# Retimed stage lags in the slot pipeline of the ternary feed-forward block

A Trainium2 kernel in raw Bass, reviewed for correctness before it was run.

## The reference

~~~python
import numpy as np
import jax
import jax.numpy as jnp
def _softmax(x, axis=-1):
    return jax.nn.softmax(x, axis=axis)
def _gelu(x):
    return jax.nn.gelu(x, approximate=True)
def _silu(x):
    return jax.nn.silu(x)
def _sigmoid(x):
    return jax.nn.sigmoid(x)
def _layernorm(x, axis=-1, eps=1e-05):
    m = jnp.mean(x, axis=axis, keepdims=True)
    v = jnp.var(x, axis=axis, keepdims=True)
    return (x - m) / jnp.sqrt(v + eps)
def _scatter_add(tgt, idx, src, axis=0):
    return tgt.at[idx].add(src)
def _segment_sum(src, seg, n):
    return jax.ops.segment_sum(src, seg, n)
kernel_name = 'mk_xattn_ffn_d2_seqx_r4_804a04'
def setup_inputs(seed: int=0):
    np.random.seed(seed)
    _w = jnp.asarray
    def _rec_inputs():
        import jax
        import jax.numpy as jnp
        _rk = jax.random.key(seed)
        x = -0.0002928 + 1 * jax.random.normal(jax.random.fold_in(_rk, 1), (4, 512, 256), jnp.float32)
        _lenS = 512 - jax.random.randint(jax.random.fold_in(_rk, 7), (4,), 0, max(1, 512 // 4) + 1, jnp.int32)
        _lenS2 = 512 - jax.random.randint(jax.random.fold_in(_rk, 8), (4,), 0, max(1, 512 // 4) + 1, jnp.int32)
        _ctx_1024P = jax.random.normal(jax.random.fold_in(_rk, 11), (4, 16, 256), jnp.float32)
        _ctx_1024c = jax.random.dirichlet(jax.random.fold_in(_rk, 511), 0.3 * jnp.ones((16,), jnp.float32), (4, 512))
        _ctx_1024t = jnp.einsum('bsk,bkd->bsd', _ctx_1024c, _ctx_1024P)
        _ctx_1024t = _ctx_1024t * jax.lax.rsqrt(jnp.mean(jnp.square(_ctx_1024t)) + 1e-12) * 0.953939
        ctx_1024 = -1.39393e-06 + 0.999914 * (_ctx_1024t + 0.3 * jax.random.normal(jax.random.fold_in(_rk, 611), (4, 512, 256), jnp.float32))
        _validS = jnp.arange(512)[None, :] < _lenS[:, None]
        _validS2 = jnp.arange(512)[None, :] < _lenS2[:, None]
        _causal = jnp.tril(jnp.ones((512, 512), dtype=bool))
        mask_Bx16xSxS2_ff0 = jnp.where(jnp.ones((4, 16, 512, 512), dtype=bool), 0.0, -1000000000.0).astype(jnp.float32)
        return (x, ctx_1024, mask_Bx16xSxS2_ff0)
    x, ctx_1024, mask_Bx16xSxS2_ff0 = _rec_inputs()
    def _L0_xattn_setup():
        import jax, jax.numpy as jnp
        import numpy as np
        B, S, D = (2, 512, 256)
        H = 16
        DH = D // H
        LAMBDA_INIT = 0.8
        EPS = 1e-05
        SCALE = 1.0 / np.sqrt(DH)
        key = jax.random.key(seed)
        ks = jax.random.split(key, 13)
        inp = {'query': jax.random.normal(ks[0], (B, S, D), jnp.float32), 'key': jax.random.normal(ks[1], (B, S, D), jnp.float32), 'value': jax.random.normal(ks[2], (B, S, D), jnp.float32), 'attn_mask': jnp.zeros((B, H, S, S), jnp.float32), 'W_q': jax.random.normal(ks[3], (D, 2 * DH * H), jnp.float32) * 0.02, 'W_k': jax.random.normal(ks[4], (D, 2 * DH * H), jnp.float32) * 0.02, 'W_v': jax.random.normal(ks[5], (D, DH * H), jnp.float32) * 0.02, 'W_o': jax.random.normal(ks[6], (DH * H, D), jnp.float32) * 0.02, 'lambda_q1': jax.random.normal(ks[7], (H, DH), jnp.float32) * 0.1, 'lambda_k1': jax.random.normal(ks[8], (H, DH), jnp.float32) * 0.1, 'lambda_q2': jax.random.normal(ks[9], (H, DH), jnp.float32) * 0.1, 'lambda_k2': jax.random.normal(ks[10], (H, DH), jnp.float32) * 0.1, 'rms_scale': jnp.ones((DH,), jnp.float32)}
        return inp
    _L0_xattn_all = _L0_xattn_setup()
    _L0_xattn_in = {k: v for k, v in _L0_xattn_all.items() if k in ('W_q', 'W_k', 'W_v', 'W_o', 'lambda_q1', 'lambda_k1', 'lambda_q2', 'lambda_k2', 'rms_scale')}
    del _L0_xattn_all
    def _L0_ffn_setup():
        import jax, jax.numpy as jnp
        import numpy as np
        D_MODEL = 256
        D_FF = 1024
        N_EXPERTS = 8
        INIT_SCALE = 0.1
        def _trunc_normal(key, shape, std):
            return std * jax.random.truncated_normal(key, -2.0, 2.0, shape, dtype=jnp.float32)
        key = jax.random.key(seed)
        ks = jax.random.split(key, 5)
        x = jax.random.normal(ks[0], (4, 256, D_MODEL), dtype=jnp.float32)
        router_W = _trunc_normal(ks[1], (D_MODEL, N_EXPERTS), INIT_SCALE / np.sqrt(D_MODEL))
        router_b = jnp.zeros((N_EXPERTS,), dtype=jnp.float32)
        W1 = _trunc_normal(ks[2], (N_EXPERTS, D_MODEL, D_FF), INIT_SCALE / np.sqrt(D_MODEL))
        b1 = jnp.zeros((N_EXPERTS, D_FF), dtype=jnp.float32)
        W2 = _trunc_normal(ks[3], (N_EXPERTS, D_FF, D_MODEL), INIT_SCALE / np.sqrt(D_FF))
        b2 = jnp.zeros((N_EXPERTS, D_MODEL), dtype=jnp.float32)
        return {'x': x, 'router_W': router_W, 'router_b': router_b, 'W1': W1, 'b1': b1, 'W2': W2, 'b2': b2}
    _L0_ffn_all = _L0_ffn_setup()
    _L0_ffn_in = {k: v for k, v in _L0_ffn_all.items() if k in ('router_W', 'router_b', 'W1', 'b1', 'W2', 'b2')}
    del _L0_ffn_all
    def _L1_xattn_setup():
        import jax, jax.numpy as jnp
        import numpy as np
        DIM = 256
        H = 16
        D = 64
        INNER = H * D
        EPS = 1e-05
        def layernorm(x, w, b):
            mu = jnp.mean(x, axis=-1, keepdims=True)
            var = jnp.var(x, axis=-1, keepdims=True)
            return (x - mu) * jax.lax.rsqrt(var + EPS) * w + b
        key = jax.random.key(seed)
        ks = jax.random.split(key, 8)
        B, N, S = (4, 64, 2048)
        s = 1.0 / np.sqrt(DIM)
        return {'latents': jax.random.normal(ks[0], (B, N, DIM), jnp.float32), 'context': jax.random.normal(ks[1], (B, S, DIM), jnp.float32), 'ln_l_w': jnp.ones((DIM,), jnp.float32), 'ln_l_b': jnp.zeros((DIM,), jnp.float32), 'ln_c_w': jnp.ones((DIM,), jnp.float32), 'ln_c_b': jnp.zeros((DIM,), jnp.float32), 'Wq': jax.random.normal(ks[2], (DIM, INNER), jnp.float32) * s, 'Wkv': jax.random.normal(ks[3], (DIM, 2 * INNER), jnp.float32) * s, 'Wo': jax.random.normal(ks[4], (INNER, DIM), jnp.float32) * (1.0 / np.sqrt(INNER)), 'bo': jnp.zeros((DIM,), jnp.float32)}
    _L1_xattn_all = _L1_xattn_setup()
    _L1_xattn_in = {k: v for k, v in _L1_xattn_all.items() if k in ('ln_l_w', 'ln_l_b', 'ln_c_w', 'ln_c_b', 'Wq', 'Wkv', 'Wo', 'bo')}
    del _L1_xattn_all
    def _L1_ffn_setup():
        import jax, jax.numpy as jnp
        import numpy as np
        B, S, D_MODEL, D_HIDDEN = (4, 512, 256, 1024)
        def act_quant(x):
            scale = 127.0 / jnp.clip(jnp.max(jnp.abs(x), axis=-1, keepdims=True), 1e-05)
            return jnp.clip(jnp.round(x * scale), -128, 127) / scale
        def weight_quant(w):
            scale = 1.0 / jnp.clip(jnp.mean(jnp.abs(w)), 1e-05)
            return jnp.clip(jnp.round(w * scale), -1, 1) / scale
        def bit_linear(x, w):
            xq = x + jax.lax.stop_gradient(act_quant(x) - x)
            wq = w + jax.lax.stop_gradient(weight_quant(w) - w)
            return jnp.einsum('bsd,hd->bsh', xq, wq)
        def depthwise_conv1d(x_bcl, w, b):
            y = jax.lax.conv_general_dilated(x_bcl, w, window_strides=(1,), padding=[(1, 1)], dimension_numbers=('NCH', 'OIH', 'NCH'), feature_group_count=x_bcl.shape[1])
            return y + b[None, :, None]
        key = jax.random.key(seed)
        ks = jax.random.split(key, 5)
        lim1 = 1.0 / np.sqrt(D_MODEL)
        lim2 = 1.0 / np.sqrt(D_HIDDEN)
        limc = 1.0 / np.sqrt(3.0)
        return {'x': jax.random.normal(ks[0], (B, S, D_MODEL), dtype=jnp.float32), 'w1': jax.random.uniform(ks[1], (D_HIDDEN, D_MODEL), jnp.float32, -lim1, lim1), 'conv_w': jax.random.uniform(ks[2], (D_HIDDEN, 1, 3), jnp.float32, -limc, limc), 'conv_b': jax.random.uniform(ks[3], (D_HIDDEN,), jnp.float32, -limc, limc), 'w2': jax.random.uniform(ks[4], (D_MODEL, D_HIDDEN), jnp.float32, -lim2, lim2)}
    _L1_ffn_all = _L1_ffn_setup()
    _L1_ffn_in = {k: v for k, v in _L1_ffn_all.items() if k in ('w1', 'conv_w', 'conv_b', 'w2')}
    del _L1_ffn_all
    return {'x': x, 'ctx_1024': ctx_1024, 'mask_Bx16xSxS2_ff0': mask_Bx16xSxS2_ff0, 'L0_xattn_W_q': _L0_xattn_in['W_q'], 'L0_xattn_W_k': _L0_xattn_in['W_k'], 'L0_xattn_W_v': _L0_xattn_in['W_v'], 'L0_xattn_W_o': _L0_xattn_in['W_o'], 'L0_xattn_lambda_q1': _L0_xattn_in['lambda_q1'], 'L0_xattn_lambda_k1': _L0_xattn_in['lambda_k1'], 'L0_xattn_lambda_q2': _L0_xattn_in['lambda_q2'], 'L0_xattn_lambda_k2': _L0_xattn_in['lambda_k2'], 'L0_xattn_rms_scale': _L0_xattn_in['rms_scale'], 'L0_ffn_router_W': _L0_ffn_in['router_W'], 'L0_ffn_router_b': _L0_ffn_in['router_b'], 'L0_ffn_W1': _L0_ffn_in['W1'], 'L0_ffn_b1': _L0_ffn_in['b1'], 'L0_ffn_W2': _L0_ffn_in['W2'], 'L0_ffn_b2': _L0_ffn_in['b2'], 'L1_xattn_ln_l_w': _L1_xattn_in['ln_l_w'], 'L1_xattn_ln_l_b': _L1_xattn_in['ln_l_b'], 'L1_xattn_ln_c_w': _L1_xattn_in['ln_c_w'], 'L1_xattn_ln_c_b': _L1_xattn_in['ln_c_b'], 'L1_xattn_Wq': _L1_xattn_in['Wq'], 'L1_xattn_Wkv': _L1_xattn_in['Wkv'], 'L1_xattn_Wo': _L1_xattn_in['Wo'], 'L1_xattn_bo': _L1_xattn_in['bo'], 'L1_ffn_w1': _L1_ffn_in['w1'], 'L1_ffn_conv_w': _L1_ffn_in['conv_w'], 'L1_ffn_conv_b': _L1_ffn_in['conv_b'], 'L1_ffn_w2': _L1_ffn_in['w2']}
def reference(x, ctx_1024, mask_Bx16xSxS2_ff0, L0_xattn_W_q, L0_xattn_W_k, L0_xattn_W_v, L0_xattn_W_o, L0_xattn_lambda_q1, L0_xattn_lambda_k1, L0_xattn_lambda_q2, L0_xattn_lambda_k2, L0_xattn_rms_scale, L0_ffn_router_W, L0_ffn_router_b, L0_ffn_W1, L0_ffn_b1, L0_ffn_W2, L0_ffn_b2, L1_xattn_ln_l_w, L1_xattn_ln_l_b, L1_xattn_ln_c_w, L1_xattn_ln_c_b, L1_xattn_Wq, L1_xattn_Wkv, L1_xattn_Wo, L1_xattn_bo, L1_ffn_w1, L1_ffn_conv_w, L1_ffn_conv_b, L1_ffn_w2):
    import jax
    import jax.numpy as jnp
    def _L0_xattn_ref(query, key, value, attn_mask, W_q, W_k, W_v, W_o, lambda_q1, lambda_k1, lambda_q2, lambda_k2, rms_scale):
        import jax, jax.numpy as jnp
        import numpy as np
        B, S, D = (2, 512, 256)
        H = 16
        DH = D // H
        LAMBDA_INIT = 0.8
        EPS = 1e-05
        SCALE = 1.0 / np.sqrt(DH)
        b, s, _ = value.shape
        q = (query @ W_q).reshape(b, s, H, 2 * DH).transpose(0, 2, 1, 3)
        k = (key @ W_k).reshape(b, s, H, 2 * DH).transpose(0, 2, 1, 3)
        v = (value @ W_v).reshape(b, s, H, DH).transpose(0, 2, 1, 3)
        q1, q2 = (q[..., :DH], q[..., DH:])
        k1, k2 = (k[..., :DH], k[..., DH:])
        lam = jnp.exp(jnp.sum(lambda_q1 * lambda_k1, -1)) - jnp.exp(jnp.sum(lambda_q2 * lambda_k2, -1)) + LAMBDA_INIT
        lam = lam[None, :, None, None]
        s1 = jnp.einsum('bhqd,bhkd->bhqk', q1, k1) * SCALE + attn_mask
        s2 = jnp.einsum('bhqd,bhkd->bhqk', q2, k2) * SCALE + attn_mask
        attn = jax.nn.softmax(s1, axis=-1) - lam * jax.nn.softmax(s2, axis=-1)
        out = jnp.einsum('bhqk,bhkd->bhqd', attn, v)
        rms = jnp.sqrt(jnp.mean(out * out, axis=-1, keepdims=True) + EPS)
        out = out / rms * rms_scale
        out = out * (1.0 - LAMBDA_INIT)
        out = out.transpose(0, 2, 1, 3).reshape(b, s, H * DH)
        return out @ W_o
    def _L0_ffn_ref(x, router_W, router_b, W1, b1, W2, b2):
        import jax, jax.numpy as jnp
        import numpy as np
        D_MODEL = 256
        D_FF = 1024
        N_EXPERTS = 8
        INIT_SCALE = 0.1
        def _trunc_normal(key, shape, std):
            return std * jax.random.truncated_normal(key, -2.0, 2.0, shape, dtype=jnp.float32)
        logits = jnp.einsum('bsd,de->bse', x.astype(jnp.float32), router_W) + router_b
        probs = jax.nn.softmax(logits, axis=-1)
        top1 = jnp.argmax(probs, axis=-1)
        mask = jax.nn.one_hot(top1, N_EXPERTS, dtype=x.dtype)
        gates = mask * probs.astype(x.dtype)
        h = jax.nn.relu(jnp.einsum('bsd,edf->besf', x, W1) + b1[:, None, :])
        y = jnp.einsum('besf,efd->besd', h, W2) + b2[:, None, :]
        out = jnp.einsum('bse,besd->bsd', gates, y)
        return out
    def _L1_xattn_ref(latents, context, ln_l_w, ln_l_b, ln_c_w, ln_c_b, Wq, Wkv, Wo, bo):
        import jax, jax.numpy as jnp
        import numpy as np
        DIM = 256
        H = 16
        D = 64
        INNER = H * D
        EPS = 1e-05
        def layernorm(x, w, b):
            mu = jnp.mean(x, axis=-1, keepdims=True)
            var = jnp.var(x, axis=-1, keepdims=True)
            return (x - mu) * jax.lax.rsqrt(var + EPS) * w + b
        b, n, _ = latents.shape
        s = context.shape[1]
        lat = layernorm(latents, ln_l_w, ln_l_b)
        ctx = layernorm(context, ln_c_w, ln_c_b)
        q = (lat @ Wq).reshape(b, n, H, D).transpose(0, 2, 1, 3)
        kv = ctx @ Wkv
        k, v = jnp.split(kv, 2, axis=-1)
        k = k.reshape(b, s, H, D).transpose(0, 2, 1, 3)
        v = v.reshape(b, s, H, D).transpose(0, 2, 1, 3)
        scale = D ** (-0.5)
        attn = jnp.einsum('bhnd,bhsd->bhns', q, k) * scale
        attn = jnp.clip(attn, -11.0, 11.0)
        attn = jax.nn.softmax(attn, axis=-1)
        out = jnp.einsum('bhns,bhsd->bhnd', attn, v)
        out = out.transpose(0, 2, 1, 3).reshape(b, n, INNER)
        return out @ Wo + bo
    def _L1_ffn_ref(x, w1, conv_w, conv_b, w2):
        import jax, jax.numpy as jnp
        import numpy as np
        B, S, D_MODEL, D_HIDDEN = (4, 512, 256, 1024)
        def act_quant(x):
            scale = 127.0 / jnp.clip(jnp.max(jnp.abs(x), axis=-1, keepdims=True), 1e-05)
            return jnp.clip(jnp.round(x * scale), -128, 127) / scale
        def weight_quant(w):
            scale = 1.0 / jnp.clip(jnp.mean(jnp.abs(w)), 1e-05)
            return jnp.clip(jnp.round(w * scale), -1, 1) / scale
        def bit_linear(x, w):
            xq = x + jax.lax.stop_gradient(act_quant(x) - x)
            wq = w + jax.lax.stop_gradient(weight_quant(w) - w)
            return jnp.einsum('bsd,hd->bsh', xq, wq)
        def depthwise_conv1d(x_bcl, w, b):
            y = jax.lax.conv_general_dilated(x_bcl, w, window_strides=(1,), padding=[(1, 1)], dimension_numbers=('NCH', 'OIH', 'NCH'), feature_group_count=x_bcl.shape[1])
            return y + b[None, :, None]
        h = bit_linear(x, w1)
        h = depthwise_conv1d(h.transpose(0, 2, 1), conv_w, conv_b)
        h = h.transpose(0, 2, 1)
        h = jax.nn.silu(h)
        return bit_linear(h, w2)
    x = x + _L0_xattn_ref(_layernorm(x, axis=-1), ctx_1024, ctx_1024, mask_Bx16xSxS2_ff0, L0_xattn_W_q, L0_xattn_W_k, L0_xattn_W_v, L0_xattn_W_o, L0_xattn_lambda_q1, L0_xattn_lambda_k1, L0_xattn_lambda_q2, L0_xattn_lambda_k2, L0_xattn_rms_scale)
    x = x + _L0_ffn_ref(_layernorm(x, axis=-1), L0_ffn_router_W, L0_ffn_router_b, L0_ffn_W1, L0_ffn_b1, L0_ffn_W2, L0_ffn_b2)
    x = x + _L1_xattn_ref(_layernorm(x, axis=-1), ctx_1024, L1_xattn_ln_l_w, L1_xattn_ln_l_b, L1_xattn_ln_c_w, L1_xattn_ln_c_b, L1_xattn_Wq, L1_xattn_Wkv, L1_xattn_Wo, L1_xattn_bo)
    x = x + _L1_ffn_ref(_layernorm(x, axis=-1), L1_ffn_w1, L1_ffn_conv_w, L1_ffn_conv_b, L1_ffn_w2)
    return x
_drawn_inputs = setup_inputs
def setup_inputs(seed=0):
    import zlib
    import numpy as np
    out = dict(_drawn_inputs(seed))
    spreads = {'L0_xattn_rms_scale': (1.0, 0.6),
     'L0_ffn_router_b': (0.0, 0.586),
     'L0_ffn_b1': (0.0, 0.8),
     'L0_ffn_b2': (0.0, 0.592),
     'L1_xattn_ln_l_w': (1.0, 0.2),
     'L1_xattn_ln_l_b': (0.0, 0.516),
     'L1_xattn_ln_c_w': (1.0, 0.2),
     'L1_xattn_ln_c_b': (0.0, 0.1),
     'L1_xattn_bo': (0.0, 0.1)}
    factors = {'L0_xattn_W_q': 3.519,
     'L0_xattn_W_k': 3.495,
     'L0_xattn_lambda_q1': 8.0,
     'L0_xattn_lambda_k1': 8.0,
     'L0_xattn_lambda_q2': 8.0,
     'L0_xattn_lambda_k2': 8.0,
     'L0_ffn_router_W': 5.455,
     'L0_ffn_W1': 8.0,
     'L0_ffn_W2': 8.0}
    for name, (base, spread) in spreads.items():
        noise = np.random.default_rng([zlib.crc32(name.encode()), seed]).standard_normal(out[name].shape)
        drawn = base * np.exp(spread * noise) if base else spread * noise
        out[name] = jnp.asarray(drawn.astype(out[name].dtype))
    for name, factor in factors.items():
        out[name] = (out[name] * factor).astype(out[name].dtype)
    return out
~~~

## The kernel before

This version passed the check below.

Parts that the change does not touch are left out, as marked.

~~~python
from contextlib import ExitStack
import numpy as np
import concourse.bass as bass
from concourse import mybir
F32 = mybir.dt.float32
BF16 = mybir.dt.bfloat16
I32 = mybir.dt.int32
ALU = mybir.AluOpType
ACT = mybir.ActivationFunctionType
AX = mybir.AxisListType
P = 128
BATCH, SEQ, DIM = 4, 512, 256
TOK_TILES = SEQ // P
ALL_TILES = BATCH * TOK_TILES
DK = DIM // P
EPS = 1e-5
DH = 16
HEADS = 16
MAPS = 2
FEATS = HEADS * MAPS * DH
FEAT_TILES = FEATS // P
MAPS_PER_TILE = P // DH
LAMBDA_INIT = 0.8
# ... lines 24 to 52 left out
def diff_attention(nc, ctx_outer, T, A):
    with ExitStack() as ctx:
        def sb(name, shape, dt=F32):
            return ctx.enter_context(nc.sbuf_tensor("a_" + name, shape, dt))
        def sem(name):
            return ctx_outer.enter_context(nc.semaphore("a_" + name))
        psum = [ctx.enter_context(nc.psum_tensor(f"a_bank{i}", [P, 512], F32)) for i in range(8)]
        score_ps, turn_ps, value_ps, job_ps = psum[0:4], psum[4:6], psum[6], psum[7]
        x_res, ident = T["x_res"], T["ident"]
        HALF = TOK_TILES // 2
        SCALE = 1.0 / float(np.sqrt(DH))
        PARTS = 3
# ... lines 65 to 98 left out
        q_parts_d = nc.dram_tensor("a_q_parts", (BATCH, PARTS, FEATS, SEQ), BF16, kind="Internal").ap()
        k_parts_d = nc.dram_tensor("a_k_parts", (BATCH, PARTS, FEATS, SEQ), BF16, kind="Internal").ap()
# ... lines 101 to 104 left out
        S = {n: sem(n) for n in names}
        pack_in = [sem(f"pack_in{f}") for f in range(FEAT_TILES)]
        START_BANKS = score_ps + turn_ps
        UNITS = HEADS * TOK_TILES
        COEF, COMBINE, TURN, COPY, VALUES, COPY_VALUES, TURN_OUT, GATHER = 5, 6, 11, 11, 16, 16, 18, 18
        OUT_SQUARES, OUT_ROOT, OUT_NORM, NEXT_XN = 14, 15, 16, 28
        PLAN = [(2, "qk", 6, 0), (5, "qk", 7, 0), (12, "v", 0, 0), (14, "v", 1, 0),
# ... lines 112 to 114 left out
        START = [("in", 0), ("in", 1), ("qk", 0), ("in", 2), ("in", 3), ("qk", 1)]
        FIRST_PLAN = [(0, "qk", 2, 0), (3, "qk", 3, 0), (6, "qk", 4, 0), (9, "qk", 5, 0), (12, "v", 0, 0), (14, "v", 1, 0),
                      (18, "qk", 6, 0), (21, "qk", 7, 0)] + [p for p in PLAN if p[3] > 0]
        ZERO_SLOTS = 26
        COPY_JOB, SPLIT_JOB, THIRD_JOB, WRITE_JOB, TAIL = 0, 1, 2, 3, 32
# ... lines 120 to 148 left out
        with nc.Block() as block:
# ... lines 150 to 347 left out
            def _(act):
                def copy_product(kind, i, c, bank=job_ps):
# ... lines 350 to 352 left out
                    elif kind == "qk":
                        act.wait_ge(S["qk_mm"], c * 8 + i + 1)
                        if not (isinstance(c, int) and c == 0 and i < 2):
                            act.wait_ge(S[f"parts_written{i % 2}"], (c * 4 + i // 2) * 16)
                        act.activation(part[:, i % 2, 0, :], bank[:, :], ACT.Copy, scale=SCALE if i % 2 else 1.0).then_inc(S["part1"], 1)
                    elif kind == "v":
                        act.wait_ge(S["v_mm"], c * 2 + i + 1)
# ... lines 360 to 403 left out
            def _(dve):
# ... lines 405 to 431 left out
                def split(i, c, bank=job_ps):
                    dve.wait_ge(S["part1"], c * 8 + i + 1)
                    if not (isinstance(c, int) and c == 0 and i < 1):
                        dve.wait_ge(S["part3"], c * 8 + i)
                    dve.scalar_tensor_tensor(out=rest[:, :], in0=bank[:, :], scalar=SCALE if i % 2 else 1.0,
                                             in1=part[:, i % 2, 0, :], op0=ALU.mult, op1=ALU.subtract).then_inc(S["rest_ready"], 1)
                normalise_x(0)
# ... lines 439 to 568 left out
DVE_A = HEADS + HEADS + 1 + 1 + 2
EXPERTS = 8
FF = 1024
FF_TILES = FF // P
SLOT_TILES = 24
FETCHED_TILES = SLOT_TILES + 2
# ... lines 575 to 591 left out
def experts(nc, ctx_outer, T, A):
    with ExitStack() as ctx:
        def sb(name, shape, dt=F32):
            return ctx.enter_context(nc.sbuf_tensor("b_" + name, shape, dt))
        def sem(name):
            return ctx_outer.enter_context(nc.semaphore("b_" + name))
        psum = [ctx.enter_context(nc.psum_tensor(f"b_bank{i}", [P, 512], F32)) for i in range(8)]
# ... lines 599 to 639 left out
        y_slots_d = T["y_sorted"] = nc.dram_tensor("b_y_sorted", (SLOT_TILES * P, DIM), F32, kind="Internal").ap()
# ... lines 641 to 644 left out
        S = {n: sem(n) for n in names}
        EB, NTILE = EXPERTS, ALL_TILES
# ... lines 647 to 879 left out
HD = 64
INNER = HEADS * HD
PAIRS = HEADS // 2
CLIP = 11.0
def cross_attention(nc, ctx_outer, T, A):
    with ExitStack() as ctx:
        def sb(name, shape, dt=F32):
            return ctx.enter_context(nc.sbuf_tensor("c_" + name, shape, dt))
        def sem(name):
            return ctx_outer.enter_context(nc.semaphore("c_" + name))
        score_ps = ctx.enter_context(nc.psum_tensor("c_scores", [P, 4, 512], F32))
        value_ps = ctx.enter_context(nc.psum_tensor("c_values", [P, 2, 512], F32))
        sum_ps = ctx.enter_context(nc.psum_tensor("c_sums", [P, 2, 512], F32))
        x_res, ident = T["x_res"], T["ident"]
        SCALE = HD ** -0.5
        LOW, HIGH = float(np.exp(-CLIP)), float(np.exp(CLIP))
# ... lines 896 to 920 left out
        S = {n: sem(n) for n in names}
        gathered = [sem(f"gathered{g}") for g in range(BATCH)]
        EARLY_JOBS = [("ctx", 0, "a"), ("ctx", 1, "a")] + [("k", f, "a") for f in range(PAIRS)]
        JOBS = EARLY_JOBS + [("v", f, "a") for f in range(8)] + [("lat", 0, "d"), ("lat", 1, "d")] + [("q", f, "ad") for f in range(PAIRS)]
        JOB_AT = {(kind, f): j for j, (kind, f, _) in enumerate(JOBS)}
        def copied(engine, upto):
            return sum(engine in e for _, _, e in JOBS[:upto])
        ACT_JOBS, DVE_JOBS, N_JOBS = copied("a", len(JOBS)), copied("d", len(JOBS)), len(JOBS)
        STEPS = PAIRS * TOK_TILES
        NORMED = PAIRS + 2
# ... lines 931 to 937 left out
        with nc.Block() as block:
# ... lines 939 to 1060 left out
            def _(act):
# ... lines 1062 to 1065 left out
                def copy_job(b, j):
                    kind, f, engines = JOBS[j]
                    if "a" not in engines:
                        return
                    if (kind, f) == ("q", 0):
                        act.wait_ge(S["half_zero"], 1)
                    bank = score_ps[:, j % 4, :]
                    act.wait_ge(S["pro_mm"], b * N_JOBS + j + 1)
                    if kind == "ctx":
                        s = act.activation(ctxT[:, f, :], bank, ACT.Identity, scale=ln_col[:, 2, f:f + 1], bias=ln_col[:, 3, f:f + 1])
                    elif kind == "q":
                        s = act.activation(q_half[0:HD, 2 * f, :], bank[0:HD, :], ACT.Copy, scale=SCALE)
                    elif kind == "k":
                        s = act.copy(kT[:, f, :], bank)
                    else:
                        s = act.copy(v[:, f // 2, (f % 2) * 512:(f % 2 + 1) * 512], bank)
                    s.then_inc(S["pro_act"], 1)
                for j in range(len(EARLY_JOBS)):
                    copy_job(0, j)
                root(0)
                def body(b, first, last):
                    for j in range(len(EARLY_JOBS), N_JOBS):
                        copy_job(b, j)
                        if first and (JOBS[j][0], JOBS[j][1]) == ("v", 2):
                            root(1)
                    for p in range(PAIRS):
                        for k in range(TOK_TILES):
                            n = p * TOK_TILES + k
                            if p >= 2:
                                act.wait_ge(S["values"], b * STEPS + n - 2 * TOK_TILES + 1)
                                if k == 0:
                                    act.wait_ge(S["summed"], b * PAIRS + p - 1)
                            act.wait_ge(S["scores"], b * STEPS + n + 1)
                            act.activation(prob[:, p % 2, k, :, :], score_ps[:, 2 * (k % 2):2 * (k % 2) + 2, :], ACT.Exp).then_inc(S["exp"], 1)
                    if not last:
                        for j in range(len(EARLY_JOBS)):
                            copy_job(b + 1, j)
                over_batches(act, body)
            @block.vector
            def _(dve):
                own = Steps(dve, S["dve_own"])
                def stats_of(i, src):
                    for t in range(ALL_TILES):
                        s = dve.bn_stats(stats[:, t, :], src[:, t, :])
                    own.done(s)
                    own.wait()
                    for t in range(ALL_TILES):
                        s = dve.bn_aggr(moments[:, i, t, :], stats[:, t, :])
                    own.done(s)
                    own.wait()
                    dve.tensor_copy(now[:, 0, i:i + 1], moments[:, i, 0, 0:1]).then_inc(S["stats_ready"], 1)
                def root_of(i):
                    dve.wait_ge(S["std_ready"], i + 1)
                    own.done(dve.reciprocal(rstd[:, i, 1, :], rstd[:, i, 0, :]))
                    own.wait()
                def normalise_input(i, b, out, src):
                    mom = moments[:, i + 1, :, :].rearrange("p (b q) c -> p b (q c)", b=BATCH)
                    rs = rstd[:, i + 1, 1, :].rearrange("p (b q) -> p b q", b=BATCH)
                    own.done(dve.tensor_copy(now[:, i, 0:8], flat(mom[:, one(b), :])))
                    own.done(dve.tensor_copy(now[:, i, 8:12], flat(rs[:, one(b), :])))
                    own.wait()
                    for q in range(TOK_TILES):
                        s = dve.tensor_scalar(out[:, q, :], src(q), now[:, i, 2 * q:2 * q + 1], now[:, i, 8 + q:9 + q], ALU.subtract, ALU.mult)
                    return s
                def ready_ctx(b):
                    dve.wait_ge(S["ctx_in"], b * 16 + 16)
                    normalise_input(1, b, ctx_raw, lambda q: ctx_raw[:, q, :]).then_inc(S["ctx_ready"], 1)
                zv = z1[:, :, :].rearrange("p (b q) d -> p b (q d)", b=BATCH)
                def ready_lat(b):
                    normalise_input(0, b, lat_b, lambda q: flat(zv[:, one(b), q * DIM:(q + 1) * DIM])).then_inc(S["lat_ready"], 1)
                ready_ctx(0)
                for t in range(ALL_TILES):
                    if t % TOK_TILES == 0:
                        dve.wait_ge(gathered[t // TOK_TILES], 16 * TOK_TILES)
                    s = dve.scalar_tensor_tensor(out=x_res[:, t, :], in0=y_tok[:, t, :], scalar=T["gate"][:, t:t + 1], in1=x_res[:, t, :],
                                                 op0=ALU.mult, op1=ALU.add)
                own.done(s)
                own.wait()
                stats_of(0, x_res)
                root_of(0)
                for t in range(ALL_TILES):
                    s = dve.tensor_scalar(z1[:, t, :], x_res[:, t, :], moments[:, 0, t, 0:1], rstd[:, 0, 1, t:t + 1], ALU.subtract, ALU.mult)
                own.done(s)
                own.wait()
                stats_of(1, z1)
                root_of(1)
                ready_lat(0)
                dve.wait_ge(S["ln_in"], 64 * DK)
                dve.wait_ge(S["half_zero"], 1)
                def copy_job(b, j):
                    kind, f, engines = JOBS[j]
                    if "d" not in engines:
                        return
                    bank = score_ps[:, j % 4, :]
                    dve.wait_ge(S["pro_mm"], b * N_JOBS + j + 1)
                    if kind == "lat":
                        s = dve.tensor_scalar(latT[:, f, :], bank, ln_col[:, 0, f:f + 1], ln_col[:, 1, f:f + 1], ALU.mult, ALU.add)
                    else:
                        s = dve.tensor_scalar(q_half[HD:P, 2 * f + 1, :], bank[HD:P, :], SCALE, None, ALU.mult)
                    s.then_inc(S["pro_dve"], 1)
                def normalise(b, g):
                    dve.wait_ge(S["sums"], b * PAIRS + g + 1)
                    own.done(dve.reciprocal(recip[:, :], sum_ps[:, g % 2, :]))
                    own.wait()
                    dve.tensor_tensor(oT[:, g, :], value_ps[:, g % 2, :], recip[:, :], ALU.mult).then_inc(S["normed"], 1)
                    dve.wait_ge(S["normed"], b * NORMED + g + 1)
                xv = x_res[:, :, :].rearrange("p (b q) d -> p b (q d)", b=BATCH)
                def body(b, first, last):
                    for j in range(N_JOBS):
                        copy_job(b, j)
                    if first:
                        dve.wait_ge(S["bo_in"], 16)
                        own.done(dve.tensor_tensor(x_res[:, :, :], x_res[:, :, :], bo[:, :].rearrange("p (a n) -> p a n", a=1)
                                                   .broadcast_to([P, ALL_TILES, DIM]), ALU.add))
                        own.wait()
                    for p in range(PAIRS + 2):
                        for k in range(TOK_TILES):
                            if p < PAIRS:
                                dve.wait_ge(S["exp"], b * STEPS + p * TOK_TILES + k + 1)
                                tile = prob[:, p % 2, k, :, :]
                                dve.tensor_scalar(tile, tile, LOW, HIGH, ALU.max, ALU.min).then_inc(S["clipped"], 1)
                            if k == 1 and p >= 2:
                                normalise(b, p - 2)
                        if p == 1 and not last:
                            ready_ctx(b + 1)
                            ready_lat(b + 1)
                    for h in range(2):
                        dve.wait_ge(S["wo_mm"], 2 * b + h + 1)
                        xq = flat(xv[:, one(b), h * 512:(h + 1) * 512])
                        dve.tensor_tensor(xq, value_ps[:, h, :], xq, ALU.add).then_inc(S["normed"], 1)
                over_batches(dve, own.over_turns(BATCH - 2, 2 + 2 + PAIRS, body))
HID = 1024
HID_TILES = HID // P
ROUND = 1.5 * 2.0 ** 23
QMAX = 127.0
RING = 8
SCALED_RING = 4
def ternary_ffn(nc, ctx_outer, T, A):
    with ExitStack() as ctx:
        def sb(name, shape, dt=F32):
            return ctx.enter_context(nc.sbuf_tensor("d_" + name, shape, dt))
        def sem(name):
            return ctx_outer.enter_context(nc.semaphore("d_" + name))
        wide_ps = [ctx.enter_context(nc.psum_tensor(f"d_wide{i}", [P, 512], F32)) for i in range(6)]
        bf_ps = [ctx.enter_context(nc.psum_tensor(f"d_bf{i}", [P, 1024], BF16)) for i in range(2)]
        x_res, ident = T["x_res"], T["ident"]
        w_tern = sb("w_tern", [P, 2, 2048], BF16)
        w1T = sb("w1T", [P, DK, HID], BF16)
        w2T = sb("w2T", [P, HID_TILES, DIM], BF16)
        ident_b = sb("ident_b", [P, P], BF16)
        ones = sb("ones", [P, P])
        tap_rows = sb("tap_rows", [HID_TILES, 4, P])
        tap_raw = sb("tap_raw", [HID_TILES, P * 3])
        taps = sb("taps", [P, 4, HID_TILES])
        w_sum = sb("w_sum", [P, 2])
        w_inv = sb("w_inv", [P, 2])
        w_scale = sb("w_scale", [P, 2])
        stats = sb("stats", [P, ALL_TILES, 6])
        moments = sb("moments", [P, ALL_TILES, 2])
        rstd = sb("rstd", [P, 2, ALL_TILES])
        tok = sb("tok", [P, 4, ALL_TILES])
        undo = sb("undo", [P, ALL_TILES * P])
        xq_b = sb("xq_b", [P, ALL_TILES, DIM], BF16)
        xqT = sb("xqT", [P, BATCH * DK, SEQ], BF16)
        h_pad = sb("h_pad", [P, RING, SEQ + 2])
        conv = sb("conv", [P, RING, SEQ])
        side = sb("side", [P, RING, SEQ])
        act_h = sb("act_h", [P, BATCH * HID_TILES, SEQ])
        up = sb("up", [P, SEQ])
        w_raw = flat(act_h[:, 24:32, :]).rearrange("p (i n) -> p i n", i=2)
        z = flat(act_h[:, 16:24, :]).rearrange("p (t d) -> p t d", d=DIM)
        spread = flat(act_h[:, 12:16, :]).rearrange("p (t n) -> p t n", n=P)
        top = sb("top", [P, SEQ])
        tok2 = sb("tok2", [P, 4, TOK_TILES])
        spread2 = sb("spread2", [P, TOK_TILES, P])
        scaled = sb("scaled", [P, SCALED_RING, SEQ])
        hq = sb("hq", [P, HID_TILES, SEQ], BF16)
        names = ("w_in taps_in ones_ready pads_zero w_summed w_total tern_ready w_turned wT_ready taps_turned taps_ready "
                 "stats_ready std_ready scales_ready half_scaled spread_ready undo_turned undo_ready xq_ready xq_turned xqT_ready h_mm h_ready centre side_added up_ready scaled_ready "
                 "conv_done silu top_done top_turned spread2_ready up_turned hq_ready y_mm y_added dve_own identb_ready").split()
        S = {n: sem(n) for n in names}
        HALF = ALL_TILES // 2
        AHEAD = 7
        TAP, TOP, TOP_TURN, TOKEN, UP_TURN, UP, SCALE, QUANT, DOWN, ADD = 5, 13, 14, 14, 15, 15, 15, 17, 21, 22
        def over_slots(eng, body):
            for s in range(-AHEAD, HID_TILES):
                body(0, s)
            with eng.Fori(1, BATCH - 1) as t:
                for s in range(HID_TILES):
                    body(t, s)
            for s in range(ADD + 1 - AHEAD):
                body(BATCH - 1, s)
        def due(t, s, lag, every=True):
            n = AHEAD + s - lag
            c, f = t + n // HID_TILES, n % HID_TILES
            if (isinstance(t, int) and not 0 <= c < BATCH) or (f and not every):
                return None, None
            return c, f
        def wait_after(eng, name, count):
            if not isinstance(count, int) or count > 0:
                eng.wait_ge(S[name], count)
        with nc.Block() as block:
            @block.sync
            def _(sp):
                sp.dma_start(w_raw[:, 0, :].rearrange("p (f d) -> p f d", d=DIM), A["L1_ffn_w1"].rearrange("(f p) d -> p f d", p=P)).then_inc(S["w_in"], 16)
                sp.dma_start(w_raw[:, 1, :].rearrange("p (o h) -> p o h", h=HID), A["L1_ffn_w2"].rearrange("(o p) h -> p o h", p=P)).then_inc(S["w_in"], 16)
                sp.dma_start(tap_raw[:, :], A["L1_ffn_conv_w"].rearrange("(f p) a j -> f (p a j)", p=P)).then_inc(S["taps_in"], 16)
                sp.dma_start(tap_rows[:, 3, :], A["L1_ffn_conv_b"].rearrange("(f p) -> f p", p=P)).then_inc(S["taps_in"], 16)
            @block.gpsimd
            def _(pool):
                pool.memset(ones[:, :], 1.0).then_inc(S["ones_ready"], 1)
                pool.memset(h_pad[:, :, :], 0.0).then_inc(S["pads_zero"], 1)
                pool.wait_ge(S["scales_ready"], 1)
                for t in range(HALF, ALL_TILES):
                    m = pool.tensor_scalar(z[:, t, :], z[:, t, :], tok[:, 2, t:t + 1], ROUND, ALU.mult, ALU.add)
                m.then_inc(S["half_scaled"], 1)
                def body(t, s):
                    c, f = due(t, s, 0)
                    if f is not None:
                        tile = conv[:, f % RING, :]
                        pool.wait_ge(S["centre"], c * HID_TILES + f + 1)
                        pool.tensor_tensor(tile, tile, side[:, f % RING, :], ALU.add).then_inc(S["side_added"], 1)
                    c, f = due(t, s, SCALE)
                    if f is not None and f < HID_TILES // 2:
                        if f == 0:
                            pool.wait_ge(S["up_ready"], c + 1)
                        g = 2 * f
                        if g >= SCALED_RING:
                            pool.wait_ge(S["hq_ready"], c * HID_TILES + g - SCALED_RING + 1)
                        pool.tensor_tensor(scaled[:, g % SCALED_RING, :], up[:, :], flat(act_h[:, bass.ds(c * HID_TILES + g, 1), :]), ALU.mult
                                           ).then_inc(S["scaled_ready"], 1)
                over_slots(pool, body)
            @block.tensor
            def _(pe):
                pe.wait_ge(S["taps_in"], 32)
                pe.wait_ge(S["taps_turned"], 1)
                for j in range(4):
                    mm = pe.transpose(wide_ps[0][:, j * HID_TILES:(j + 1) * HID_TILES], tap_rows[:, j, :], ident[0:HID_TILES, 0:HID_TILES])
                mm.then_inc(S["taps_turned"], 1)
                pe.wait_ge(S["ones_ready"], 1)
                pe.wait_ge(S["w_summed"], 2)
                pe.matmul(wide_ps[1][:, 0:2], ones[:, :], w_sum[:, :], start=True, stop=True).then_inc(S["w_total"], 1)
                pe.wait_ge(S["spread_ready"], 1)
                for b in range(BATCH):
                    for q in range(TOK_TILES):
                        mm = pe.transpose(wide_ps[2 + b][:, q * P:(q + 1) * P], spread[:, b * TOK_TILES + q, :], ident[:, :])
                    mm.then_inc(S["undo_turned"], 1)
                pe.wait_ge(S["xq_ready"], 1)
                for b in range(BATCH):
                    if b >= 2:
                        pe.wait_ge(S["xqT_ready"], b - 1)
                    for k in range(DK):
                        for q in range(TOK_TILES):
                            mm = pe.transpose(bf_ps[b % 2][:, (k * TOK_TILES + q) * P:(k * TOK_TILES + q + 1) * P],
                                              xq_b[:, b * TOK_TILES + q, k * P:(k + 1) * P], ident_b[:, :])
                    mm.then_inc(S["xq_turned"], 1)
                pe.wait_ge(S["xqT_ready"], BATCH)
                pe.wait_ge(S["tern_ready"], 1)
                for o in range(DK):
                    for f in range(HID_TILES):
                        mm = pe.transpose(bf_ps[o][:, f * P:(f + 1) * P], w_tern[:, 1, o * HID + f * P:o * HID + (f + 1) * P], ident_b[:, :])
                mm.then_inc(S["w_turned"], 1)
                pe.wait_ge(S["tern_ready"], 2)
                pe.wait_ge(S["wT_ready"], 1)
                for k in range(DK):
                    for f in range(HID_TILES):
                        mm = pe.transpose(bf_ps[k][:, f * P:(f + 1) * P], w_tern[:, 0, f * DIM + k * P:f * DIM + (k + 1) * P], ident_b[:, :])
                mm.then_inc(S["w_turned"], 1)
                pe.wait_ge(S["wT_ready"], 2)
                pe.wait_ge(S["undo_ready"], 1)
                pe.wait_ge(S["taps_ready"], 1)
                def body(t, s):
                    c, f = due(t, s, 0)
                    if f is not None:
                        wait_after(pe, "h_ready", c * HID_TILES + f - 1)
                        for k in range(DK):
                            mm = pe.matmul(wide_ps[f % 2][:, :], w1T[:, k, f * P:(f + 1) * P], flat(xqT[:, bass.ds(c * DK + k, 1), :]), start=k == 0, stop=k == DK - 1)
                        mm.then_inc(S["h_mm"], 1)
                    c, _ = due(t, s, TOP_TURN, False)
                    if c is not None:
                        pe.wait_ge(S["top_done"], c + 1)
                        for q in range(TOK_TILES):
                            mm = pe.transpose(wide_ps[2][:, q * P:(q + 1) * P], top[:, q * P:(q + 1) * P], ident[:, :])
                        mm.then_inc(S["top_turned"], 1)
                    c, _ = due(t, s, UP_TURN, False)
                    if c is not None:
                        pe.wait_ge(S["spread2_ready"], c + 1)
                        for q in range(TOK_TILES):
                            mm = pe.transpose(wide_ps[3][:, q * P:(q + 1) * P], spread2[:, q, :], ident[:, :])
                        mm.then_inc(S["up_turned"], 1)
                    c, _ = due(t, s, DOWN, False)
                    if c is not None:
                        pe.wait_ge(S["hq_ready"], (c + 1) * HID_TILES)
                        for q in range(TOK_TILES):
                            for f in range(HID_TILES):
                                mm = pe.matmul(wide_ps[4 + q // 2][:, (q % 2) * DIM:(q % 2 + 1) * DIM], hq[:, f, q * P:(q + 1) * P], w2T[:, f, :],
                                               start=f == 0, stop=f == HID_TILES - 1)
                            if q % 2:
                                mm.then_inc(S["y_mm"], 1)
                over_slots(pe, body)
            @block.scalar
            def _(act):
                act.wait_ge(S["stats_ready"], 1)
                act.activation(rstd[:, 0, :], moments[:, :, 1], ACT.Sqrt, bias=T["eps"][:, :]).then_inc(S["std_ready"], 1)
                act.wait_ge(S["w_in"], 32)
                for i in range(2):
                    act.activation(flat(act_h[:, 0:4, :]), w_raw[:, i, :], ACT.Abs, accum_out=w_sum[:, i:i + 1]).then_inc(S["w_summed"], 1)
                    act.wait_ge(S["w_summed"], i + 1)
                for b in range(BATCH):
                    act.wait_ge(S["undo_turned"], b + 1)
                    s = act.copy(undo[:, b * SEQ:(b + 1) * SEQ], wide_ps[2 + b][:, :])
                s.then_inc(S["undo_ready"], 1)
                for b in range(BATCH):
                    act.wait_ge(S["xq_turned"], b + 1)
                    act.copy(flat(xqT[:, b * DK:(b + 1) * DK, :]), bf_ps[b % 2][:, :]).then_inc(S["xqT_ready"], 1)
                act.wait_ge(S["w_turned"], 1)
                for o in range(DK):
                    s = act.copy(w2T[:, :, o * P:(o + 1) * P], bf_ps[o][:, :].rearrange("p (f n) -> p f n", n=P))
                s.then_inc(S["wT_ready"], 1)
                act.wait_ge(S["w_turned"], 2)
                for k in range(DK):
                    s = act.copy(w1T[:, k, :], bf_ps[k][:, :])
                s.then_inc(S["wT_ready"], 1)
                act.wait_ge(S["taps_ready"], 1)
                act.wait_ge(S["pads_zero"], 1)
                def body(t, s):
                    c, f = due(t, s, 0)
                    if f is not None:
                        n = c * HID_TILES + f
                        act.wait_ge(S["h_ready"], n + 1)
                        wait_after(act, "silu", n - RING + 1)
                        act.activation(conv[:, f % RING, :], h_pad[:, f % RING, 1:SEQ + 1], ACT.Identity, scale=taps[:, 1, f:f + 1], bias=taps[:, 3, f:f + 1])
                        act.activation(side[:, f % RING, :], h_pad[:, f % RING, 0:SEQ], ACT.Copy, scale=taps[:, 0, f:f + 1]).then_inc(S["centre"], 1)
                    c, _ = due(t, s, UP, False)
                    if c is not None:
                        act.wait_ge(S["up_turned"], c + 1)
                        act.copy(up[:, :], wide_ps[3][:, :]).then_inc(S["up_ready"], 1)
                    c, f = due(t, s, TAP)
                    if f is not None:
                        act.wait_ge(S["conv_done"], c * HID_TILES + f + 1)
                        act.activation(flat(act_h[:, bass.ds(c * HID_TILES + f, 1), :]), conv[:, f % RING, :], ACT.Silu).then_inc(S["silu"], 1)
                over_slots(act, body)
            @block.vector
            def _(dve):
                own = Steps(dve, S["dve_own"])
                def do(instruction):
                    own.done(instruction)
                    own.wait()
                dve.tensor_copy(ident_b[:, :], ident[:, :]).then_inc(S["identb_ready"], 1)
                s = layernorm_all(dve, own, S["stats_ready"], S["std_ready"], 1, x_res, stats, moments, rstd, z)
                do(s)
                dve.wait_ge(S["taps_in"], 32)
                for j in range(3):
                    s = dve.tensor_copy(tap_rows[:, j, :], tap_raw[:, :].rearrange("f (p j) -> f j p", j=3)[:, j, :])
                s.then_inc(S["taps_turned"], 1)
                do(dve.tensor_reduce(tok[:, 0, :], z[:, :, :], AX.X, ALU.max, apply_absolute_value=True))
                do(dve.tensor_scalar(tok[:, 0, :], tok[:, 0, :], 1e-5, None, ALU.max))
                dve.tensor_scalar(tok[:, 3, :], tok[:, 0, :], 1.0 / QMAX, None, ALU.mult)
                do(dve.reciprocal(tok[:, 1, :], tok[:, 0, :]))
                dve.tensor_scalar(tok[:, 2, :], tok[:, 1, :], QMAX, None, ALU.mult).then_inc(S["scales_ready"], 1)
                dve.wait_ge(S["scales_ready"], 1)
                dve.wait_ge(S["ones_ready"], 1)
                dve.tensor_tensor(spread[:, :, :], ones[:, :].rearrange("p (a n) -> p a n", a=1).broadcast_to([P, ALL_TILES, P]),
                                  tok[:, 3, :].rearrange("p (t a) -> p t a", a=1).broadcast_to([P, ALL_TILES, P]), ALU.mult).then_inc(S["spread_ready"], 1)
# ... lines 1430 to 1458 left out
                def body(t, s):
                    c, f = due(t, s, 0)
                    if f is not None:
# ... lines 1462 to 1464 left out
                        dve.tensor_tensor(h_pad[:, f % RING, 1:SEQ + 1], wide_ps[f % 2][:, :], undo[:, bass.ds(c * SEQ, SEQ)], ALU.mult).then_inc(S["h_ready"], 1)
                    c, f = due(t, s, TAP)
                    if f is not None:
                        tile = conv[:, f % RING, :]
                        dve.wait_ge(S["side_added"], c * HID_TILES + f + 1)
                        dve.scalar_tensor_tensor(out=tile, in0=h_pad[:, f % RING, 2:SEQ + 2], scalar=taps[:, 2, f:f + 1], in1=tile,
                                                 op0=ALU.mult, op1=ALU.add).then_inc(S["conv_done"], 1)
                    c, _ = due(t, s, ADD, False)
                    if c is not None:
                        for q in range(TOK_TILES):
                            dve.wait_ge(S["y_mm"], 2 * c + q // 2 + 1)
                            xq = flat(xv[:, bass.ds(c, 1), q * DIM:(q + 1) * DIM])
                            dve.scalar_tensor_tensor(out=xq, in0=wide_ps[4 + q // 2][:, (q % 2) * DIM:(q % 2 + 1) * DIM], scalar=tok2[:, 3, q:q + 1], in1=xq,
                                                     op0=ALU.mult, op1=ALU.add).then_inc(S["y_added"], 1)
                    c, _ = due(t, s, TOP, False)
                    if c is not None:
                        dve.wait_ge(S["silu"], (c + 1) * HID_TILES)
                        dve.tensor_reduce(top[:, :], act_h[:, bass.ds(c * HID_TILES, HID_TILES), :].rearrange("p f n -> p n f"), AX.X, ALU.max,
                                          apply_absolute_value=True).then_inc(S["top_done"], 1)
                    c, _ = due(t, s, TOKEN, False)
                    if c is not None:
                        token_scales(c)
                    c, f = due(t, s, QUANT)
                    if f is not None and f < HID_TILES // 2:
                        g = 2 * f
# ... lines 1490 to 1509 left out
STEPS_D = 8
def program(nc, A, out):
    with ExitStack() as ctx:
        T = {}
        T["x_res"] = ctx.enter_context(nc.sbuf_tensor("x_res", [P, ALL_TILES, DIM], F32))
        T["ident"] = ctx.enter_context(nc.sbuf_tensor("ident", [P, P], F32))
        T["eps"] = ctx.enter_context(nc.sbuf_tensor("eps", [P, 1], F32))
        T["slot"] = ctx.enter_context(nc.sbuf_tensor("slot", [P, ALL_TILES], I32))
        T["gate"] = ctx.enter_context(nc.sbuf_tensor("gate", [P, ALL_TILES], F32))
        T["moments"] = ctx.enter_context(nc.sbuf_tensor("moments", [P, 3, ALL_TILES, 2], F32))
        T["rstd"] = ctx.enter_context(nc.sbuf_tensor("rstd", [P, 3, 2, ALL_TILES], F32))
        T["zeros"] = ctx.enter_context(nc.sbuf_tensor("zeros", [P, DIM], F32))
        T["slots_zeroed"] = ctx.enter_context(nc.semaphore("slots_zeroed"))
        T["x_sorted"] = nc.dram_tensor("x_sorted", (FETCHED_TILES * P, DIM), F32, kind="Internal").ap()
        T["zero_count"] = 16 * FETCHED_TILES
        T["ident_ready"] = ctx.enter_context(nc.semaphore("ident_ready"))
        T["stored"] = ctx.enter_context(nc.semaphore("stored"))
# ... lines 1527 to 1545 left out
_OUT = (BATCH, SEQ, DIM)
def kernel(**inputs):
# ... lines 1548 to 1551 left out
    for name, value in inputs.items():
        a = np.ascontiguousarray(value)
        arrays[f"in_{name}_dram"] = a
        args[name] = nc.dram_tensor(f"in_{name}_dram", a.shape, mybir.dt.from_np(a.dtype), kind="ExternalInput").ap()
    out = nc.dram_tensor("out_0_dram", _OUT, F32, kind="ExternalOutput").ap()
# ... lines 1557 to 1560 left out
~~~

## The change

The ternary feed-forward block runs as one software pipeline over slots: each engine handles hidden tile `AHEAD + s - lag` for every stage. The change brings the tap stage one slot closer to the up-projection. The per-token maximum, its turns, the scaling, the quantisation and the down-projection move with it, while the residual add keeps its slot. The aim is a shorter latency from a hidden tile to its quantised form, with more room between the down matmuls and the add that consumes them.

~~~diff
--- before.py
+++ after.py
@@ -1245,9 +1245,9 @@
                  "conv_done silu top_done top_turned spread2_ready up_turned hq_ready y_mm y_added dve_own identb_ready").split()
         S = {n: sem(n) for n in names}
         HALF = ALL_TILES // 2
         AHEAD = 7
-        TAP, TOP, TOP_TURN, TOKEN, UP_TURN, UP, SCALE, QUANT, DOWN, ADD = 5, 13, 14, 14, 15, 15, 15, 17, 21, 22
+        TAP, TOP, TOP_TURN, TOKEN, UP_TURN, UP, SCALE, QUANT, DOWN, ADD = 4, 12, 13, 13, 14, 14, 14, 16, 20, 22
         def over_slots(eng, body):
             for s in range(-AHEAD, HID_TILES):
                 body(0, s)
             with eng.Fori(1, BATCH - 1) as t:
~~~

## The check

The check is the build for the chip, then a run in the instruction-level simulator with its race detector on. The run must end, and the outputs must be finite and agree with the reference within bounds. The ways it can end:

A. it passes
B. a data race: two accesses to the same memory (SBUF, PSUM or DRAM) that nothing orders, a PSUM bank conflict among them
C. a semaphore race: a wait that different increments can meet, or an increment or clear that is not ordered with a wait and can change what the wait sees
D. deadlock or hang: instructions wait on each other for ever, whether the build finds the cycle, the simulator stops, or the run times out
E. NaN or inf turns up in an output or on the way
F. wrong values: finite, but they differ from the reference by more than the check allows
G. a read of memory that was never written or still holds another tile's data, or an access out of bounds
H. the build refuses the kernel: no space, an operand or instruction that the hardware rules do not allow, or a check of the builder such as low-precision accumulation
I. the chip stops the program with an error

## The review, before the run

Write n = 8t + s + 7 for the slot. A stage with lag L handles item n − L. `over_slots` covers n = 0..14 statically, 15..30 in the `Fori`, and 31..46 at the end.

**Coverage.** The last items are SCALE f=3 of batch 3 at slot 41, QUANT at 43, DOWN at 44 and ADD at 46, so all fit. In the `Fori`, QUANT at s=0 gives f=7, which `f < HID_TILES // 2` rejects. SCALE starts at item 1 or later. No negative batch is reached at t=1. UP, UP_TURN and the first SCALE move from s=0 of the next turn to s=7 of the same turn. TOKEN and QUANT stay in their turns, so the vector engine's own step count per turn should not change.

**What moved relative to what.** All changed lags fall by one together, so their mutual distances are the same. Only two relations differ: lag 0 to everything else, and everything else to ADD.

**Lag 0 against TAP.**
- Vector TAP at slot n needs `side_added` n−3, which the pool gives at slot n−4.
- Scalar `wait_after(act, "silu", n - RING + 1)` needs item n−8. Its Silu was issued at slot n−4.
- The `h_pad` and `conv` rings of 8 gain slack.

**Deadlock.** The chain for batch c:
- The last Silu is at 8c+11, TOP at 8c+12, and TOP_TURN and TOKEN at 8c+13.
- UP_TURN, UP and the first SCALE are at 8c+14, QUANT at 8c+16..19, DOWN at 8c+20 and ADD at 8c+22.
- The pool's wait on `hq_ready` for g=4 at slot 8c+16 meets QUANT f=0 at the same vector slot. That QUANT needs only the pool's slot 8c+14.

No cycle appears.

**PSUM.** `wide_ps[4]` and `[5]` are rewritten by DOWN(c+1) at 8c+28. That follows `hq_ready` from QUANT(c+1), which follows ADD(c) on the vector engine. Banks 2 and 3 are protected by the same chains as before.

**Single SBUF buffers.**
- `hq`: QUANT(c+1) at 8c+24 comes after ADD(c) waited on `y_mm`. Safe.
- `top`, `spread2`, `up`, `scaled`: their users all shifted together. Safe.
- `tok2`: this is the place that deserves the least trust.

**`tok2`.** It is one buffer, `sb("tok2", [P, 4, TOK_TILES])`, with no batch index. ADD(c) reads `scalar=tok2[:, 3, q:q + 1]`, the factor that undoes batch c's activation scale. `token_scales(c)` is not shown, but by the pattern of `tok` it writes all four rows.

Before the change, TOKEN(c+1) fell at slot 8(c+1)+14 = 8c+22, the same slot as ADD(c). In the vector body the ADD block stands before the TOKEN block, so the old factors were read just before they were replaced.

Now TOKEN(c+1) falls at 8(c+1)+13 = 8c+21, one slot before ADD(c) at 8c+22. In the `Fori`:
- `due(t, 6, 13)` gives c = t.
- `due(t, 7, 22)` gives c = t−1.

At t=1, s=6 writes batch 1's scales, and s=7 then adds batch 0's product with them. The same happens to batches 1 and 2. Only batch 3 has no later TOKEN and stays right.

**How it would show.** Both accesses are on the vector engine in program order. Each is finite and written, so NaN, an unwritten read and a hang are unlikely. A race report needs the row-3 write to have no own wait after it. The matching prologue writes `tok[:, 3, :]` and then does `do(dve.reciprocal(...))`, which would fence it.

The error multiplies each token's feed-forward output by the ratio of two batches' per-token maxima. This is plausibly off by ten percent or more per token, over three quarters of the output. The feed-forward term is smaller than the residual, so a loose bound could hide it. The three-part bf16 splits in the first attention suggest that near-fp32 agreement is wanted.

Chances: A 8%, B 9%, C 1%, D 3%, E 1%, F 76%, G 1%, H 1%, I 0%.

Forecast: F.

## The result

The version gave wrong values.

~~~text
output 0 (4, 512, 256): relative error 3.448e-02 (under 2e-2 is asked for); farthest at (0, 104, 180): 0.7620252370834351 for 1.5263597965240479
~~~

## The repair

A later version passed the same check. Against the failing version:

~~~diff
--- before.py
+++ after.py
@@ -1240,19 +1240,19 @@
         spread2 = sb("spread2", [P, TOK_TILES, P])
         scaled = sb("scaled", [P, SCALED_RING, SEQ])
         hq = sb("hq", [P, HID_TILES, SEQ], BF16)
         names = ("w_in taps_in ones_ready pads_zero w_summed w_total tern_ready w_turned wT_ready taps_turned taps_ready "
                  "stats_ready std_ready scales_ready half_scaled spread_ready undo_turned undo_ready xq_ready xq_turned xqT_ready h_mm h_ready centre side_added up_ready scaled_ready "
                  "conv_done silu top_done top_turned spread2_ready up_turned hq_ready y_mm y_added dve_own identb_ready").split()
         S = {n: sem(n) for n in names}
         HALF = ALL_TILES // 2
         AHEAD = 7
-        TAP, TOP, TOP_TURN, TOKEN, UP_TURN, UP, SCALE, QUANT, DOWN, ADD = 4, 12, 13, 13, 14, 14, 14, 16, 20, 22
+        TAP, TOP, TOP_TURN, TOKEN, UP_TURN, UP, SCALE, QUANT, DOWN, ADD = 4, 12, 13, 13, 14, 14, 14, 16, 20, 21
         def over_slots(eng, body):
             for s in range(-AHEAD, HID_TILES):
                 body(0, s)
             with eng.Fori(1, BATCH - 1) as t:
                 for s in range(HID_TILES):
                     body(t, s)
             for s in range(ADD + 1 - AHEAD):
                 body(BATCH - 1, s)
         def due(t, s, lag, every=True):
~~~

## Why

**The fault.** The change lowers every later lag in the tuple by one except the last:

`TAP, TOP, TOP_TURN, TOKEN, UP_TURN, UP, SCALE, QUANT, DOWN, ADD = 4, 12, 13, 13, 14, 14, 14, 16, 20, 22`

`ADD` stays at 22 while `TOKEN` drops from 14 to 13. These two stages share one buffer, `tok2 = sb("tok2", [P, 4, TOK_TILES])`, which has no batch index. The residual add of batch c reads `scalar=tok2[:, 3, q:q + 1]`, the factor that undoes the quantisation scale of batch c. `token_scales(c)` produces that batch's scales; its body is left out above.

**The order of events.** Number the slots n = 8t + s + 7, with `HID_TILES` equal to 8. A once-per-batch stage with lag L runs for batch c at slot 8c + L.

- Before the change, `TOKEN` of batch c+1 ran at 8c + 8 + 14 = 8c + 22. `ADD` of batch c also ran at 8c + 22. In the vector body the `ADD` block stands above the `TOKEN` block, so the old factors were read just before they were replaced.
- After the change, `TOKEN` of batch c+1 runs at 8c + 21, and `ADD` of batch c still runs at 8c + 22. The replacement now comes first.

Counted out:

| Batch added | `TOKEN` of the next batch | `ADD` |
|---|---|---|
| 0 | batch 1, t=1, s=6 | t=1, s=7 |
| 1 | batch 2, t=2, s=6 | t=2, s=7 |
| 2 | batch 3, t=3, s=6 | t=3, s=7 |
| 3 | none | own factors still in place |

Batches 0, 1 and 2 therefore multiply their down-projection by the next batch's per-token factor. The product is finite, and everything read has been written. Both blocks stand in the vector engine's program and the run ended, so the result was a wrong number and not a stall.

**The message.** It reports a relative error of 3.448e-02 where under 2e-2 is asked for. The farthest element is at (0, 104, 180), in batch 0, one of the three batches this mechanism spoils. The value is 0.762 for 1.526. The gap of about 0.764 would be the down-projection output times the difference of the two factors; the printed text does not let either be computed. The residual does not pass through the wrong factor, which fits an overall error of a few percent.

**The repair.** It changes one number, `ADD` from 22 to 21. `TOKEN` of batch c+1 and `ADD` of batch c then meet again at slot 8c + 21, and the order of blocks in the vector body puts the read first. This cures the fault by restoring the order of the version that passed. `over_slots` ends at `range(ADD + 1 - AHEAD)`, so the tail also loses its last slot; `ADD` of batch 3 now falls at 45, which is the new last slot. That shortening follows from the number and has no part in the cure.

The order still rests on a lag difference of exactly `HID_TILES` plus the textual order of the two blocks. Giving `tok2` a batch-parity index would remove that dependence (not run).

**Not settled.** No per-batch errors are printed, so the claim that batch 3 stays right is inferred. That `token_scales` rewrites row 3 is inferred too, and the waits around that write cannot be read from the lines above; the printed message reports no race.

## On a chip

Most likely the chip would give wrong values too, because the overwrite of `tok2` is issued before the read on the same engine. This rests on the order of the code, and on the Trainium skill's page "PSUM — Partial Sum Buffer", which says the VectorE queue is strictly first-in, first-out. Issue order alone does not make a write visible: the skill's page "VectorE: DVE Perf Modes" reports per-partition scalar operands read stale when no semaphore or other vector instruction stands between. For batches 0 and 1 the `h_pad` and tap instructions of the next slot stand between; for batch 2 none is shown, so there it rests on the waits in `token_scales`, which are not shown. No chip run is shown.

## The review in hindsight

The review found the fault and chose the right letter. The deciding step was to sort the moved lags into pairs that shifted together and pairs that did not: "Only two relations differ: lag 0 to everything else, and everything else to ADD." That left few buffers to examine, and `tok2` was the one SBUF buffer read by `ADD` and rewritten by a shifted stage with no batch index.

It then computed both slots, 8c+21 against 8c+22, and noticed that the earlier version depended on the `ADD` block standing before the `TOKEN` block within one slot. The repair, which moves only `ADD`, is consistent with this.

It also argued correctly why NaN, an unwritten read and a hang were unlikely, since both accesses are on the vector engine and every value is finite and written. It inferred that `token_scales` rewrites row 3 from the pattern of `tok`, and said so openly. The outcome is consistent with that inference.

## What to carry to other kernels

When the lags of a software pipeline are changed, list the pairs whose distance changed, and for each single buffer compare the slot of the next batch's write with the slot of this batch's last read. A pair on one engine that meets in the same slot is issued in the order of blocks in the body, so it has no slot of slack; on different engines a shared slot orders nothing, and the semaphore waits must be checked. Two accesses on one engine in program order can be finite, written and still belong to the wrong batch; here the comparison with the reference was what caught it.
